# A change to a kernel

A Trainium2 kernel in raw Bass. Each change is traced through the code before it is run; then its result is given, and at the end why.

## The inputs

The reference program's inputs, by name, type and shape:

~~~text
L0_attn_x: float32 [8, 512, 128]
L0_attn_ln_g: float32 [128]
L0_attn_ln_b: float32 [128]
L0_attn_w_qkv: float32 [128, 384]
L0_attn_b_qkv: float32 [384]
L0_attn_w_rel: float32 [8, 16]
L0_attn_w_out: float32 [128, 128]
L0_attn_b_out: float32 [128]
L0_ffn_router_w: float32 [8, 128]
L0_ffn_W1: float32 [8, 128, 512]
L0_ffn_b1: float32 [8, 512]
L0_ffn_W2: float32 [8, 512, 128]
L0_ffn_b2: float32 [8, 128]
L1_attn_W_B: float32 [128, 128]
L1_attn_b_B: float32 [128]
L1_attn_W_C: float32 [128, 128]
L1_attn_b_C: float32 [128]
L1_attn_W_dt1: float32 [128, 32]
L1_attn_b_dt1: float32 [32]
L1_attn_W_dt2: float32 [32, 128]
L1_attn_b_dt2: float32 [128]
L1_attn_omega_base: float32 [128]
L1_attn_D: float32 [128]
L1_attn_W_out: float32 [128, 128]
L1_attn_b_out: float32 [128]
L1_ffn_gate_w: float32 [16, 128]
L1_ffn_w1: float32 [16, 128, 64]
L1_ffn_w2: float32 [16, 64, 128]
L1_ffn_w3: float32 [16, 128, 64]
L1_ffn_ws1: float32 [128, 128]
L1_ffn_ws2: float32 [128, 128]
L1_ffn_ws3: float32 [128, 128]
L2_attn_wq: float32 [128, 64]
L2_attn_bq: float32 [64]
L2_attn_wk: float32 [128, 64]
L2_attn_bk: float32 [64]
L2_attn_wv: float32 [128, 64]
L2_attn_bv: float32 [64]
L2_attn_wo: float32 [64, 128]
L2_attn_bo: float32 [128]
L2_ffn_Wg: float32 [128, 8]
L2_ffn_bg: float32 [8]
L2_ffn_W1: float32 [8, 128, 128]
L2_ffn_b1: float32 [8, 128]
L2_ffn_W2: float32 [8, 128, 128]
L2_ffn_b2: float32 [8, 128]
L3_attn_u: float32 [128, 16]
L3_attn_v: float32 [128, 16]
L3_attn_decay_logit: float32 [16]
L3_attn_alpha_logit: float32 [16]
L3_attn_k_base_gate_logit: float32 []
L3_attn_k_base_kernel: float32 [4]
L3_attn_proj_w: float32 [128, 128]
L3_attn_proj_b: float32 [128]
L3_attn_norm1_w: float32 [128]
L3_attn_norm2_w: float32 [128]
L3_attn_mlp_w1: float32 [128, 512]
L3_attn_mlp_b1: float32 [512]
L3_attn_mlp_w2: float32 [512, 128]
L3_attn_mlp_b2: float32 [128]
L3_ffn_wg: float32 [128, 8]
L3_ffn_W: float32 [8, 128, 128]
L3_ffn_b: float32 [8, 128]
~~~

## The kernel

This version passes the check below. Parts that the changes do not touch are left out, as marked.

~~~python
import numpy as np
import concourse.bass as bass
from concourse import mybir
from contextlib import ExitStack
FP = mybir.dt.float32
BF = mybir.dt.bfloat16
I32 = mybir.dt.int32
ACT = mybir.ActivationFunctionType
ALU = mybir.AluOpType
AX = mybir.AxisListType
B, S, D = 8, 512, 128
P = 128
NT = B * S // P
TC = S // P
# ... lines 15 to 18 left out
        sb = lambda n, s, d=FP: ctx.enter_context(nc.sbuf_tensor(n, s, d))
# ... lines 20 to 22 left out
        self.ident = sb("ident", [P, P])
# ... lines 24 to 30 left out
    def sb(self, name, shape, dt=FP):
        return self.ctx.enter_context(self.nc.sbuf_tensor(f"{self.tag}_{name}", shape, dt))
    def ps(self, name, shape=(P, 512), dt=FP):
        return self.ctx.enter_context(self.nc.psum_tensor(f"{self.tag}_{name}", list(shape), dt))
    def sem(self, name):
        handle = self.nc.alloc_semaphore(name=f"{self.tag}_{name}")
        Scope.used.append(handle)
        return handle
# ... lines 39 to 44 left out
def col(v):
    return v.rearrange("(n a) -> n a", a=1)
def normalise_and_route(nc, net, tag, w, E, lg, bias=None, kept=None, prefetch=(), fetched=None):
    with ExitStack() as ctx:
        p = Scope(nc, ctx, tag + "_nr")
        xn = [p.sb(f"xn{i}", [P, TC, D]) for i in range(B if kept is not None else 2)]
        NX = len(xn)
# ... lines 52 to 133 left out
def bcast(ap, n):
    return ap.unsqueeze(len(ap.shape)).to_broadcast(list(ap.shape) + [n])
# ... lines 136 to 176 left out
def over_tiles(v, n):
    return v.unsqueeze(1).to_broadcast([v.shape[0], n, v.shape[1]])
def prefix_steps(nc, p, E):
    tri = p.sb("tri", [P, P])
    tot, scan, one = p.sb("tot", [P, NT, E]), p.sb("scan", [P, NT, E]), p.sb("one", [P, NT])
# ... lines 182 to 190 left out
    def on_tensor(pe, net, mask):
        pe.wait_ge(tri_ready, 1)
        pe.wait_ge(mask_ready, 1)
        flat = mask.rearrange("p t e -> p (t e)")
# ... lines 195 to 215 left out
def capacity_by_probability(nc, net, r, cap, tag, ahead):
    E, TH = r.E, P // r.E
    rounds, K = 14, 4
    with ExitStack() as ctx:
        p = Scope(nc, ctx, tag + "_cap")
        key, cmp, loc = p.sb("key", [P, NT, E]), p.sb("cmp", [P, NT, E]), p.sb("loc", [P, NT, E])
        own, same = p.sb("own", [P, E]), p.sb("same", [P, TH, E])
# ... lines 223 to 228 left out
        kps, gps, eps = p.ps("kps"), p.ps("gps"), p.ps("eps")
        cps, aps = p.ps("cps", [P, K - 1]), p.ps("aps", [P, E])
# ... lines 231 to 237 left out
        flat = lambda m: m[:, :, :].rearrange("p t e -> p (t e)")
# ... lines 239 to 349 left out
def relative_attention(nc, net, d):
    a = lambda n: d[f"L0_attn_{n}"]
    HD, NH = 8, 16
# ... lines 353 to 365 left out
    with ExitStack() as ctx:
        p = Scope(nc, ctx, "a0")
        Q, K = p.sb("Q", [P, NH, S], BF), p.sb("K", [P, NH, S], BF)
# ... lines 369 to 381 left out
        f = [p.sb(f"f{t}", [P, S]) for t in "qk"]
        parts = [p.sb(f"parts{t}", [P, 3, S], BF) for t in "qk"]
# ... lines 384 to 388 left out
        aps = [p.ps(f"aps{i}") for i in range(3)]
# ... lines 390 to 402 left out
        split_done = [p.sem(f"split_{n}") for n in "qk"]
        stored = [p.sem(f"stored_{n}") for n in "qk"]
# ... lines 405 to 432 left out
        before = mps_before()
# ... lines 434 to 583 left out
        def _(pe):
# ... lines 585 to 636 left out
            def project(b):
                pe.wait_ge(otn_done, b + 1)
                claim("project", b)
                for q in range(TC):
                    last = nc.tensor.matmul(mps[:, q * P:(q + 1) * P], OTn[:, q * P:(q + 1) * P], wo[:, :],
                                            start=True, stop=True)
                last.then_inc(y_done, 1)
# ... lines 644 to 903 left out
        tid, at = p.sb("tid", [P, n_tiles]), p.sb("at", [P, NT])
# ... lines 905 to 984 left out
def tiles_by_expert(nc, net, N, expert_of, token, weights, F, fetched, n_fetched, xs, ys):
    E, W = weights.shape[1:]
    nf = F // P
    UP, DOWN, B1, B2 = 0, F, F + nf * D, F + nf * D + nf
    NB, NX = 4, 8
    with ExitStack() as ctx:
        p = Scope(nc, ctx, "m0e")
        x, y = [p.sb(f"x{i}", [P, D]) for i in range(NX)], [p.sb(f"y{i}", [P, D]) for i in range(NB)]
        two = lambda name, shape: [p.sb(f"{name}{i}", shape) for i in range(2)]
        xT, hT, ws = two("xT", [P, P]), two("hT", [P, nf, P]), [p.sb(f"ws{i}", [P, W]) for i in range(3)]
# ... lines 995 to 1117 left out
        E, _, I = f("w1").shape
# ... lines 1119 to 1137 left out
def memory_and_swiglu(nc, net, d, mw, place, ys):
# ... lines 1139 to 1141 left out
    E, _, I = f("w1").shape
# ... lines 1143 to 1150 left out
    with ExitStack() as ctx:
# ... lines 1152 to 1154 left out
        Dg, turns, half_pi, one = p.sb("Dg", [P, P]), p.sb("turns", [P, 1]), p.sb("half_pi", [P, 1]), p.sb("one", [P, S])
        back, bst0 = [p.sb(f"back{c}", [P, TC, D]) for c in range(B)], p.sb("bst0", [P, TC, 6])
        two = lambda n, s=S, q=P: [p.sb(f"{n}{i}", [q, s]) for i in range(2)]
# ... lines 1158 to 1191 left out
        here = lambda c: 0 <= c < B
# ... lines 1193 to 1249 left out
        def _(pe):
# ... lines 1251 to 1272 left out
            def outer(c):
                pe.wait_ge(r_done, c + 1)
                wait(pe, o_added, c)
                for q in range(TC):
                    tok = slice(q * P, (q + 1) * P)
# ... lines 1278 to 1444 left out
        def _(v):
            tt, ts, stt = nc.vector.tensor_tensor, nc.vector.tensor_scalar, nc.vector.scalar_tensor_tensor
# ... lines 1447 to 1603 left out
def causal_and_gelu(nc, net, d):
    a = lambda n: d[f"L2_attn_{n}"]
    H, E = a("wq").shape[1], 8
    scale = H ** -0.5
    SPLACE = ((1, 0), (2, 0), (1, P), (0, 0))
    PROB = (0, P, 3 * P, 6 * P)
    TPLACE = ((0, 0), (1, 0), (2, 0), (1, 3 * P))
    ORDER = (1, 0, 2, 3)
    with ExitStack() as ctx:
        p = Scope(nc, ctx, "c")
        two = lambda n, s, q=P, t=FP: [p.sb(f"{n}{i}", [q, *s], t) for i in range(2)]
# ... lines 1615 to 1619 left out
        rows = nc.dram_tensor("choice_rows", (B, E, S), FP, kind="Internal").ap()
        std = p.sb("std", [P, NT])
        xn1, xc, qk, kT, V = two("xn1", [TC, D]), two("xc", [S]), two("qk", [S]), two("kT", [S], H), two("V", [TC, H])
# ... lines 1623 to 1636 left out
        rest_zeroed = p.sem("rest_zeroed")
        scale_set, bias_scaled, bvb_done, bc_ready, bc_done = (
            p.sem(n) for n in ("scale_set", "bias_scaled", "bvb_done", "bc_ready", "bc_done"))
        std_done, xn1_done, x1_turned, xc_done, qk_ready, qk_done, k_moved, v_ready, v_done = (
            p.sem(n) for n in ("std_done", "xn1_done", "x1_turned", "xc_done", "qk_ready", "qk_done", "k_moved", "v_ready",
# ... lines 1642 to 1644 left out
        x_biased, o_added, measured, std1_done, xn2_done, x2_turned, xT_done = (
            p.sem(n) for n in ("x_biased", "o_added", "measured", "std1_done", "xn2_done", "x2_turned", "xT_done"))
# ... lines 1647 to 1651 left out
        def here(c):
            return 0 <= c < B
        def wait_for(eng, sem, c, each=1):
            n = each * (min(c, B - 1) + 1)
            if n > 0:
                eng.wait_ge(sem, n)
        tiles = lambda c: slice(TC * c, TC * (c + 1))
        tok = lambda k: slice(k * P, (k + 1) * P)
# ... lines 1660 to 1662 left out
        def _(sp):
            def move_keys(c):
                sp.wait_ge(qk_done, c + 1)
                wait_for(sp, s_ready, c - 2, TC)
                sp.dma_start(kT[c % 2][:, :], qk[c % 2][H:2 * H, :]).then_inc(k_moved, 16)
            def spread_choice(c):
                sp.wait_ge(ohT_done, c + 1)
                sp.dma_start(rows[c, :, :], ohT[c % 2][0:E, :]).then_inc(row_stored, 16)
# ... lines 1671 to 1673 left out
                for i in range(E // 2):
                    sp.dma_start(G[c % 2][:, 2 * i:2 * i + 2, :],
                                 rows[c, 2 * i:2 * i + 2, :].unsqueeze(0).to_broadcast([P, 2, S])).then_inc(G_loaded[i], 16)
            sp.dma_start(wqk[:, 0:H], a("wq")).then_inc(qk_loaded, 16)
            sp.dma_start(wqk[:, H:2 * H], a("wk")).then_inc(qk_loaded, 16)
            sp.dma_start(qkb[0:H, :], col(a("bq"))).then_inc(qk_loaded, 16)
            sp.dma_start(qkb[H:2 * H, :], col(a("bk"))).then_inc(qk_loaded, 16)
            sp.dma_start(wv[:, :], a("wv")).then_inc(v_loaded, 16)
            sp.dma_start(wo[:, :], a("wo")).then_inc(o_loaded, 16)
            sp.dma_start(bv[:, :], col(a("bv"))).then_inc(o_loaded, 16)
            sp.dma_start(bo[:, :], row(a("bo")).to_broadcast([P, D])).then_inc(o_loaded, 16)
            sp.dma_start(wg[:, :], d["L2_ffn_Wg"]).then_inc(g_loaded, 16)
            sp.dma_start(bg[:, :], row(d["L2_ffn_bg"]).to_broadcast([P, E])).then_inc(g_loaded, 16)
# ... lines 1687 to 1689 left out
            sp.wait_ge(rest_zeroed, 1)
# ... lines 1691 to 1697 left out
        def _(pool):
            def add_bias(c):
                pool.wait_ge(xn1_done, c + 1)
                xt = net.x[:, tiles(c), :]
                nc.gpsimd.tensor_tensor(xt, xt, over_tiles(bc[:, :], TC), ALU.add).then_inc(x_biased, 1)
# ... lines 1703 to 1719 left out
            nc.gpsimd.memset(b2[:, :], 0.0).then_inc(rest_zeroed, 1)
# ... lines 1721 to 1728 left out
        def _(pe):
# ... lines 1730 to 1743 left out
            def scores(c):
                pe.wait_ge(qk_done, c + 1)
                pe.wait_ge(k_moved, 16 * (c + 1))
                wait_for(pe, PT_done, c - 1)
                for q in ORDER:
                    bank, off = SPLACE[q]
# ... lines 1750 to 1752 left out
            def turn_prob(c):
                pe.wait_ge(p_done, c + 1)
                for k in range(TC):
                    bank, off = TPLACE[k]
# ... lines 1757 to 1768 left out
            def project(c):
                pe.wait_ge(z_done, c + 1)
                for k in range(TC):
                    last = nc.tensor.matmul(ups[:, tok(k)], zT[c % 2][:, tok(k)], wo[:, :], start=True, stop=True)
                last.then_inc(o_ready, 1)
            def turn_second(c):
                pe.wait_ge(xn2_done, c + 1)
                wait_for(pe, qk_done, c + 1)
# ... lines 1777 to 1865 left out
        def _(act):
            def copy_weighed(c):
                act.wait_ge(z_ready, c + 1)
                wait_for(act, o_ready, c - 2)
                nc.scalar.activation(zT[c % 2][:, :], ups[0:H, :], ACT.Copy).then_inc(z_done, 1)
            def gelu(c, e):
                u = E * c + e
                act.wait_ge(up_done, u + 1)
                if e == 0:
                    wait_for(act, y_done, c - 2)
                nc.scalar.activation(h[c % 2][:, e, :], hps[u % 2][:, :], ACT.Gelu, bias=b1[:, e:e + 1]).then_inc(h_done, 1)
            def copy_first(c):
                act.wait_ge(x1_turned, c + 1)
                wait_for(act, v_ready, c - 2)
                nc.scalar.activation(xc[c % 2][:, :], tps[:, :], ACT.Copy).then_inc(xc_done, 1)
            def copy_queries_and_keys(c):
# ... lines 1882 to 1884 left out
                nc.scalar.activation(qk[c % 2][:, :], tps[:, :], ACT.Identity, scale=qks[:, :],
                                     bias=qkb[:, :]).then_inc(qk_done, 1)
            def copy_values(c):
                act.wait_ge(v_ready, c + 1)
                wait_for(act, z_ready, c - 2)
                nc.scalar.activation(V[c % 2][:, :, :].rearrange("p a b -> p (a b)"), ups[:, 0:TC * H],
                                     ACT.Copy).then_inc(v_done, 1)
# ... lines 1892 to 1896 left out
            def exponentials(c):
# ... lines 1898 to 1900 left out
                for q in ORDER:
                    bank, off = SPLACE[q]
# ... lines 1903 to 1906 left out
            def copy_choice(c):
                act.wait_ge(oh_turned, c + 1)
                act.wait_ge(rest_zeroed, 1)
                wait_for(act, row_stored, c - 2, 16)
                wait_for(act, y_done, c - 2)
                nc.scalar.activation(ohT[c % 2][0:E, :], ups[0:E, :], ACT.Copy).then_inc(ohT_done, 1)
# ... lines 1913 to 1942 left out
        def _(v):
            tt, ts, stt = nc.vector.tensor_tensor, nc.vector.tensor_scalar, nc.vector.scalar_tensor_tensor
            def normal_first(c):
                wait_for(v, x1_turned, c - 2)
                for k in range(TC):
                    n = TC * c + k
                    last = ts(xn1[c % 2][:, k, :], net.x[:, n, :], net.stat[:, n, 0:1], net.rstd[:, n:n + 1],
                              ALU.subtract, ALU.mult)
                last.then_inc(xn1_done, 1)
            def maxima(c):
                wait_for(v, p_done, c - 2)
                for i, q in enumerate(ORDER):
                    bank, off = SPLACE[q]
                    v.wait_ge(s_ready, TC * c + (1, 3, 3, 4)[i])
                    dg = sps[bank][:, off + q * P:off + (q + 1) * P]
                    tt(dg, dg, mask[:, :], ALU.add)
                v.drain()
                for q in ORDER:
                    bank, off = SPLACE[q]
                    last = nc.vector.tensor_reduce(nb[c % 2][:, q:q + 1], sps[bank][:, off:off + (q + 1) * P], AX.X, ALU.max,
                                                   negate=True)
                last.then_inc(nb_done, 1)
            def copy_prob(c):
                v.wait_ge(p_turned, c + 1)
                wait_for(v, z_ready, c - 2)
                for k in range(TC):
                    bank, off = TPLACE[k]
                    last = nc.vector.tensor_copy(PT[k][c % 2][:, :], sps[bank][:, off:off + (TC - k) * P])
                last.then_inc(PT_done, 1)
            def add_attention(c):
                v.wait_ge(o_ready, c + 1)
                v.wait_ge(p_done, c + 1)
                v.wait_ge(x_biased, c + 1)
                nc.vector.reciprocal(ri[c % 2][:, :], sums[c % 2][:, :])
                v.drain()
                for k in range(TC):
                    xt = net.x[:, TC * c + k, :]
                    last = stt(xt, ups[:, tok(k)], ri[c % 2][:, k:k + 1], xt, ALU.mult, ALU.add)
# ... lines 1981 to 1989 left out
            def normal_second(c):
# ... lines 1991 to 1994 left out
                for k in range(TC):
                    n = TC * c + k
                    last = ts(xn2[c % 2][:, k, :], net.x[:, n, :], net.stat[:, n, 0:1], std1[c % 2][:, k:k + 1],
# ... lines 1998 to 2003 left out
            def choose(c):
                v.wait_ge(lg_ready, c + 1)
                wait_for(v, oh_turned, c - 2)
                tt(lg[c % 2][:, :, :], ups[:, 0:TC * E].rearrange("p (t e) -> p t e", e=E), over_tiles(bg[:, :], TC),
# ... lines 2008 to 2010 left out
            def add_output(c):
                v.wait_ge(y_done, c + 1)
                xt = net.x[:, tiles(c), :]
                tt(xt, xt, yps[:, :, :], ALU.add).then_inc(y_added, 1)
            def keep_chosen(c, e):
                v.wait_ge(h_done, E * c + e + 1)
                v.wait_ge(G_loaded[e // 2], 16 * (c + 1))
                tt(h[c % 2][:, e, :], h[c % 2][:, e, :], G[c % 2][:, e, :], ALU.mult).then_inc(vector_kept, 1)
# ... lines 2019 to 2031 left out
            tt(qkb[:, :], qkb[:, :], qks[:, :], ALU.mult).then_inc(bias_scaled, 1)
            v.wait_ge(o_loaded, 48)
            nc.vector.tensor_copy(bvb[:, :], bv[:, :].to_broadcast([H, P])).then_inc(bvb_done, 1)
            v.wait_ge(mask_ready, 1)
            for s in steps:
# ... lines 2037 to 2054 left out
                if s + 2 == 0:
                    v.wait_ge(bc_ready, 1)
                    tt(bc[:, :], ups[:, 0:D], bo[:, :], ALU.add).then_inc(bc_done, 1)
# ... lines 2058 to 2066 left out
                if here(s + 2):
                    copy_prob(s + 2)
def decay_and_mlp(nc, net, d, wg, E, lg):
    a = lambda n: d[f"L3_attn_{n}"]
# ... lines 2071 to 2077 stand in the diff
        p = Scope(nc, ctx, "d")
# ... lines 2079 to 2085 stand in the diff
        dcol, gP = p.sb("dcol", [ST + R, 1]), p.sb("gP", [ST + R, 1])
        tab, causal = p.sb("tab", [P, 2 * (NB + 1), R]), p.sb("causal", [P, P])
# ... lines 2088 to 2118 stand in the diff
            p.sem(n) for n in ("measured", "std3_done", "xn3_done", "x3_turned", "xT_done", "lg_done", "lg_taken"))
        block = ctx.enter_context(nc.Block())
        def here(c):
            return 0 <= c < B
        def wait_for(eng, sem, c, each=1):
            n = each * (min(c, B - 1) + 1)
            if n > 0:
                eng.wait_ge(sem, n)
        tiles = lambda c: slice(TC * c, TC * (c + 1))
        tok = lambda k: slice(k * P, (k + 1) * P)
        steps = range(-2, B + 1)
        @block.sync
        def _(sp):
            sp.dma_start(dcol[ST:ST + R, :], col(a("decay_logit"))).then_inc(tab_loaded, 16)
            sp.dma_start(dlb[:, :], row(a("decay_logit")).to_broadcast([P, R])).then_inc(tab_loaded, 16)
# ... lines 2134 to 2143 stand in the diff
            sp.dma_start(w1[:, :], a("mlp_w1")).then_inc(mlp_loaded, 16)
            sp.dma_start(b1[:, :], a("mlp_b1")).then_inc(mlp_loaded, 16)
            sp.dma_start(w2[:, :, :], a("mlp_w2").rearrange("(g f) d -> f g d", f=P)).then_inc(mlp_loaded, 16)
            sp.dma_start(wr[:, :], wg).then_inc(wr_loaded, 16)
        @block.gpsimd
        def _(pool):
            def residual(c):
                pool.wait_ge(hn_done, c + 1)
                wait_for(pool, xn2_done, c - 3)
                hc = h[c % 3]
                nc.gpsimd.tensor_tensor(hc[:, :, :], hn[c % 3][:, :, :], bcast(back[:, tiles(c)], D),
                                        ALU.mult).then_inc(h_scaled, 1)
                pool.wait_ge(h_scaled, c + 1)
# ... lines 2157 to 2162 stand in the diff
                xt = net.x[:, tiles(c), :]
                nc.gpsimd.tensor_tensor(xt, xt, h[c % 3][:, :, :], ALU.add).then_inc(x_ready, 1)
            nc.gpsimd.memset(tiny[:, :], EPS_RMS * LN_EPS).then_inc(tiny_set, 1)
            io = dict(allow_small_or_imprecise_dtypes=True)
            nc.gpsimd.iota(tab[:, 0:NB, :], pattern=[[-SUB, NB], [0, R]], base=0, channel_multiplier=1, **io)
            nc.gpsimd.iota(tab[:, NB, :], pattern=[[0, R]], base=0, channel_multiplier=1, **io)
            nc.gpsimd.iota(tab[:, NB + 1:2 * NB + 1, :], pattern=[[SUB, NB], [0, R]], base=0, channel_multiplier=-1, **io)
            nc.gpsimd.iota(tab[:, 2 * NB + 1, :], pattern=[[0, R]], base=P, channel_multiplier=-1, **io).then_inc(counted, 1)
            nc.gpsimd.memset(causal[:, :], 1.0).then_inc(counted, 1)
# ... lines 2172 to 2177 stand in the diff
                                    base=0, pattern=[[-SUB, NB], [0, R]], channel_multiplier=1).then_inc(masked, 1)
            pool.wait_ge(masked, 1)
            nc.gpsimd.affine_select(out=own, in_=own, compare_op=ALU.is_ge, fill=0.0,
# ... lines 2181 to 2189 stand in the diff
        def _(pe):
            def turn_first(c):
                pe.wait_ge(hn_done, c + 1)
                wait_for(pe, xT_done, c - 4)
# ... lines 2194 to 2246 stand in the diff
                for k in range(TC):
                    last = nc.tensor.transpose(qps[:, tok(k)], xn2[c % 2][:, k, :], net.ident[:, :])
                last.then_inc(x2_turned, 1)
            def up(c, f):
                n = NF * c + f
                if f == 0:
                    pe.wait_ge(x2T_done, c + 1)
                if n >= 2:
                    pe.wait_ge(gelu_done, n - 1)
                nc.tensor.matmul(ups[n % 2][:, :], w1[:, tok(f)], x2T[c % 2][:, :], start=True, stop=True).then_inc(up_done, 1)
            def down(c, k):
                if k == 0:
                    pe.wait_ge(gelu_done, NF * (c + 1))
                    wait_for(pe, x_added, c - 1)
                for f in range(NF):
                    last = nc.tensor.matmul(yps[:, k, :], hb[c % 2][:, f, tok(k)], w2[:, f, :],
                                            start=(f == 0), stop=(f == NF - 1))
                if k == TC - 1:
                    last.then_inc(y_done, 1)
            def turn_third(c):
                pe.wait_ge(xn3_done, c + 1)
                wait_for(pe, hT_done, c + 3)
                for k in range(TC):
                    last = nc.tensor.transpose(tps[:, tok(k)], xn3[c % 2][:, k, :], net.ident[:, :])
# ... lines 2271 to 2277 stand in the diff
                last.then_inc(lg_done, 1)
            for s in steps:
                if here(s + 1):
# ... lines 2281 to 2287 left out
                if here(s):
                    if s == 0:
                        pe.wait_ge(mlp_loaded, 64)
                    up(s, 0)
# ... lines 2292 to 2312 stand in the diff
                if here(s - 1):
                    if s - 1 == 0:
                        pe.wait_ge(wr_loaded, 16)
# ... lines 2316 to 2318 left out
                    down(s, 3)
        @block.scalar
        def _(act):
# ... lines 2322 to 2327 stand in the diff
                wait_for(act, up_done, c - 2, NF)
# ... lines 2329 to 2335 stand in the diff
                wait_for(act, xn3_done, c - 2)
                nc.scalar.activation(std3[c % 2][:, :], net.stat[:, tiles(c), 1], ACT.Sqrt,
                                     bias=net.epst[:, 0:1]).then_inc(std3_done, 1)
            def gelu(c, f):
                n = NF * c + f
                act.wait_ge(up_done, n + 1)
                if f == 0:
                    wait_for(act, y_done, c - 2)
                nc.scalar.activation(hb[c % 2][:, f, :], ups[n % 2][:, :], ACT.Gelu_apprx_tanh,
                                     bias=b1[:, f:f + 1]).then_inc(gelu_done, 1)
# ... lines 2346 to 2355 stand in the diff
            def root_second(c):
                act.wait_ge(h2_done, c + 1)
                wait_for(act, xn2_done, c - 2)
# ... lines 2359 to 2363 left out
            act.wait_ge(tiny_set, 1)
            nc.scalar.activation(std[:, :], net.stat[:, :, 1], ACT.Sqrt, bias=net.epst[:, 0:1]).then_inc(root_done, 1)
            nc.scalar.activation(std1[:, :], net.stat[:, :, 1], ACT.Sqrt, bias=tiny[:, :],
                                 scale=1.0 + EPS_RMS).then_inc(root_done, 1)
            act.wait_ge(tab_loaded, 80)
            for t in (dlb[:, :], alb[:, :], gate[:, :], dcol[ST:ST + R, :]):
# ... lines 2370 to 2373 left out
            nc.scalar.activation(dcol[ST:ST + R, :], dcol[ST:ST + R, :], ACT.Ln)
            nc.scalar.activation(dlb[:, :], dlb[:, :], ACT.Ln).then_inc(ln_done, 1)
            act.wait_ge(grown, 1)
            nc.scalar.activation(tab[:, :, :], tab[:, :, :], ACT.Exp)
            nc.scalar.activation(gP[ST:ST + R, :], dcol[ST:ST + R, :], ACT.Exp, scale=float(P)).then_inc(exp_done, 1)
            for s in steps:
                if here(s + 1):
                    copy_factors(s + 1)
                if here(s):
                    if s == 0:
                        act.wait_ge(mlp_loaded, 64)
                    copy_second(s)
                if here(s + 2) and s + 2 > 0:
                    copy_first(s + 2)
# ... lines 2388 to 2399 stand in the diff
                    root_second(s + 1)
        @block.vector
        def _(v):
# ... lines 2403 to 2409 stand in the diff
                    last = ts(hn[c % 3][:, k, :], net.x[:, n, :], net.stat[:, n, 0:1], s1[:, n:n + 1],
# ... lines 2411 to 2420 stand in the diff
            def spread_factors(c):
                wait_for(v, qk_turned, c - 2)
                wait_for(v, in_done, c - 2)
                v.wait_ge(rn_rooted, c + 1)
                ts(rn[c % 2][:, :, :], rn[c % 2][:, :, :], 1e-8, None, ALU.max)
# ... lines 2426 to 2461 stand in the diff
                nc.vector.reciprocal(r2[c % 2][:, :], ss[c % 2][:, :])
                v.drain()
                v.wait_ge(x_ready, c + 1)
                tt(xn2[c % 2][:, :, :], h[c % 3][:, :, :], bcast(r2[c % 2][:, :], D), ALU.mult).then_inc(xn2_done, 1)
            def add_output(c):
                v.wait_ge(y_done, c + 1)
                v.wait_ge(x_ready, c + 1)
                xt = net.x[:, tiles(c), :]
                tt(xt, xt, yps[:, :, :], ALU.add).then_inc(x_added, 1)
# ... lines 2471 to 2478 left out
            def normal_third(c):
# ... lines 2480 to 2483 left out
                for k in range(TC):
                    n = TC * c + k
                    last = ts(xn3[c % 2][:, k, :], net.x[:, n, :], net.stat[:, n, 0:1], std3[c % 2][:, k:k + 1],
                              ALU.subtract, ALU.mult)
                last.then_inc(xn3_done, 1)
            def take_logits(c):
                v.wait_ge(lg_done, c + 1)
                nc.vector.tensor_copy(flat(lg[:, tiles(c), :]), small[:, 0:TC * E]).then_inc(lg_taken, 1)
            v.wait_ge(root_done, 2)
            nc.vector.reciprocal(s1[:, :], std1[:, :])
            nc.vector.reciprocal(std[:, :], std[:, :])
# ... lines 2495 to 2502 stand in the diff
            v.wait_ge(sig_done, 1)
            ts(dcol[ST:ST + R, :], dcol[ST:ST + R, :], 0.15, 1.0, ALU.max, ALU.min)
            ts(dlb[:, :], dlb[:, :], 0.15, 1.0, ALU.max, ALU.min).then_inc(clipped, 1)
            ts(ker[:, :], ker[:, :], gate[:, :], None, ALU.mult)
            v.drain()
            ts(G0[:, :], net.ident[:, :], ker[:, 0:1], None, ALU.mult)
            ts(G1[:, :], net.ident[:, 0:K - 1], 0.0, None, ALU.mult)
# ... lines 2510 to 2521 stand in the diff
                if here(s - 1):
                    add_output(s - 1)
                if here(s + 1):
# ... lines 2525 to 2554 left out
def moe_linear_products(nc, net, d, r, E, out):
    HALF = E // 2
    with ExitStack() as ctx:
# ... lines 2558 to 2581 left out
        def _(pe):
            def turn_gates(c):
                if c >= 1:
                    pe.wait_ge(gT_done, c)
                nc.tensor.transpose(tps[0:TC * E, 0:P], r.gate[:, TC * c:TC * (c + 1), :].rearrange("p a b -> p (a b)"),
                                    net.ident[:, :]).then_inc(turned, 1)
# ... lines 2588 to 2615 left out
        def _(act):
            def keep_gates(c):
# ... lines 2618 to 2620 left out
                nc.scalar.activation(gT[c % 2][:, :], tps[0:TC * E, 0:P], ACT.Copy).then_inc(gT_done, 1)
            keep_gates(0)
            for t in range(NT):
# ... lines 2624 to 2626 left out
                for e in range(HALF, E):
                    last = nc.scalar.activation(s[t % 3][:, e - HALF, :], yps[t % 3][:, e, :], ACT.Copy,
# ... lines 2629 to 2663 left out
        net = Net(nc, ctx)
# ... lines 2665 to 2727 left out
~~~

## The check

Each version is built for the chip and then run in the instruction-level simulator with its race detector on. The run must end, and the outputs must be finite and agree with the reference within bounds. A version can fail by a data race, a semaphore race, a deadlock, NaN or inf, wrong values, a read of memory that it has not written, or a refusal by the build. The simulator fills memory that was never written with NaN and refuses most reads of bytes that still belong to an earlier tile.

## Change 1, to the kernel above

~~~diff
--- before.py
+++ after.py
@@ -2071,7 +2071,8 @@
     R, K, F = a("u").shape[1], a("k_base_kernel").shape[0], a("mlp_w1").shape[1]
     SUB = 32
     NB, NF = P // SUB, F // P
-    QR, ST = NB * R, 64
+    QR, ST, PREV = NB * R, 64, 96
+    W = 2 * R + D
     EPS_RMS = 1e-6
     assert QR <= ST
     with ExitStack() as ctx:
@@ -2079,7 +2080,7 @@
         two = lambda n, s, q=P: [p.sb(f"{n}{i}", [q, *s]) for i in range(2)]
         std, s1, std1, back = p.sb("std", [P, NT]), p.sb("s1", [P, NT]), p.sb("std1", [P, NT]), p.sb("back", [P, NT])
         tiny, n1, n2 = p.sb("tiny", [P, 1]), p.sb("n1", [P, 1]), p.sb("n2", [P, 1])
-        uv, proj = p.sb("uv", [P, 2 * R]), p.sb("proj", [P, D])
+        wide = p.sb("wide", [P, W])
         pb, mb, wr = p.sb("pb", [P, D]), p.sb("mb", [P, D]), p.sb("wr", [P, E])
         w1, w2, b1 = p.sb("w1", [P, F]), p.sb("w2", [P, NF, D]), p.sb("b1", [P, NF])
         dlb, alb, gate, ker = p.sb("dlb", [P, R]), p.sb("alb", [P, R]), p.sb("gate", [P, 1]), p.sb("ker", [P, K])
@@ -2088,31 +2089,31 @@
         G0, G1 = p.sb("G0", [P, P]), p.sb("G1", [P, K - 1])
         hn = [p.sb(f"hn{i}", [P, TC, D]) for i in range(3)]
         h = [p.sb(f"h{i}", [P, TC, D]) for i in range(3)]
-        hT, qk, sq = two("hT", [S]), two("qk", [TC, 2 * R]), two("sq", [TC, 2 * R])
+        hT, hq, sq = two("hT", [S]), two("hq", [TC, W]), two("sq", [TC, 2 * R])
         rn, Q5, K5 = two("rn", [TC, 2]), two("Q5", [TC, NB + 1, R]), two("K5", [TC, NB + 1, R])
         qn = two("qn", [TC, 2 * R])
-        QT, KT = two("QT", [S], ST + R), two("KT", [S], ST)
-        AT, SS, T = two("AT", [S]), two("SS", [TC, D], ST + R), two("T", [S])
+        QT, KT = two("QT", [S]), two("KT", [S])
+        AT, SS = two("AT", [S]), two("SS", [TC, D])
         junk, ss, r2 = p.sb("junk", [P, TC, D]), two("ss", [TC]), two("r2", [TC])
         xn2, x2T, hb = two("xn2", [TC, D]), two("x2T", [S]), two("hb", [NF, S])
         bst, std3, xn3 = two("bst", [TC, 6]), two("std3", [TC]), two("xn3", [TC, D])
         tps, qps, kps = p.ps("tps"), p.ps("qps"), p.ps("kps")
         small, aps, yps = p.ps("small"), p.ps("aps"), p.ps("yps", [P, TC, D])
         ups = [p.ps(f"ups{i}") for i in range(2)]
-        tab_loaded, uv_loaded, proj_loaded, pb_loaded, mlp_loaded, wr_loaded = (
-            p.sem(n) for n in ("tab_loaded", "uv_loaded", "proj_loaded", "pb_loaded", "mlp_loaded", "wr_loaded"))
+        tab_loaded, wide_loaded, pb_loaded, mlp_loaded, wr_loaded = (
+            p.sem(n) for n in ("tab_loaded", "wide_loaded", "pb_loaded", "mlp_loaded", "wr_loaded"))
         counted, sig_done, clipped, ln_done, grown, exp_done, tab_scaled, masked, tab_ready = (
             p.sem(n) for n in ("counted", "sig_done", "clipped", "ln_done", "grown", "exp_done", "tab_scaled", "masked",
                                "tab_ready"))
-        tiny_set, root_done, back_done, uv_scaled, conv_ready = (
-            p.sem(n) for n in ("tiny_set", "root_done", "back_done", "uv_scaled", "conv_ready"))
-        hn_done, h_turned, hT_done, uv_done, qk_squared, rn_rooted, qk_done = (
-            p.sem(n) for n in ("hn_done", "h_turned", "hT_done", "uv_done", "qk_squared", "rn_rooted", "qk_done"))
-        qk_turned, QT_done, KT_done, in_done, AT_done, SS_done, dec_done, T_done, proj_done = (
-            p.sem(n) for n in ("qk_turned", "QT_done", "KT_done", "in_done", "AT_done", "SS_done", "dec_done", "T_done",
-                               "proj_done"))
-        qk_taken, h_scaled, h_ready, h2_done, x_biased, x_ready = (
-            p.sem(n) for n in ("qk_taken", "h_scaled", "h_ready", "h2_done", "x_biased", "x_ready"))
+        tiny_set, root_done, back_done, wide_scaled, conv_ready, rest_zeroed = (
+            p.sem(n) for n in ("tiny_set", "root_done", "back_done", "wide_scaled", "conv_ready", "rest_zeroed"))
+        hn_done, h_turned, hT_done, hq_ready, hq_done, qk_squared, rn_rooted, qk_done = (
+            p.sem(n) for n in ("hn_done", "h_turned", "hT_done", "hq_ready", "hq_done", "qk_squared", "rn_rooted", "qk_done"))
+        qk_turned, QT_done, KT_done, st_done, in_done, in_taken, AT_done, SS_done, prev_done, dec_done = (
+            p.sem(n) for n in ("qk_turned", "QT_done", "KT_done", "st_done", "in_done", "in_taken", "AT_done", "SS_done",
+                               "prev_done", "dec_done"))
+        h_scaled, h_ready, h2_done, x_biased, x_ready = (
+            p.sem(n) for n in ("h_scaled", "h_ready", "h2_done", "x_biased", "x_ready"))
         r2_rooted, xn2_done, x2_turned, x2T_done, up_done, gelu_done, y_done, x_added = (
             p.sem(n) for n in ("r2_rooted", "xn2_done", "x2_turned", "x2T_done", "up_done", "gelu_done", "y_done", "x_added"))
         measured, std3_done, xn3_done, x3_turned, xT_done, lg_done, lg_taken = (
@@ -2134,10 +2135,10 @@
             sp.dma_start(alb[:, :], row(a("alpha_logit")).to_broadcast([P, R])).then_inc(tab_loaded, 16)
             sp.dma_start(gate[:, :], row(a("k_base_gate_logit")).to_broadcast([P, 1])).then_inc(tab_loaded, 16)
             sp.dma_start(ker[:, :], row(a("k_base_kernel")).to_broadcast([P, K])).then_inc(tab_loaded, 16)
-            sp.dma_start(n1[:, :], col(a("norm1_w"))).then_inc(uv_loaded, 16)
-            sp.dma_start(uv[:, 0:R], a("u")).then_inc(uv_loaded, 16)
-            sp.dma_start(uv[:, R:2 * R], a("v")).then_inc(uv_loaded, 16)
-            sp.dma_start(proj[:, :], a("proj_w")).then_inc(proj_loaded, 16)
+            sp.dma_start(n1[:, :], col(a("norm1_w"))).then_inc(wide_loaded, 16)
+            sp.dma_start(wide[:, 0:R], a("u")).then_inc(wide_loaded, 16)
+            sp.dma_start(wide[:, R:2 * R], a("v")).then_inc(wide_loaded, 16)
+            sp.dma_start(wide[:, 2 * R:W], a("proj_w")).then_inc(wide_loaded, 16)
             sp.dma_start(pb[:, :], row(a("proj_b")).to_broadcast([P, D])).then_inc(pb_loaded, 16)
             sp.dma_start(mb[:, :], row(a("mlp_b2")).to_broadcast([P, D])).then_inc(pb_loaded, 16)
             sp.dma_start(n2[:, :], col(a("norm2_w"))).then_inc(mlp_loaded, 16)
@@ -2157,6 +2158,12 @@
                 nc.gpsimd.tensor_tensor(hc[:, :, :], hc[:, :, :], over_tiles(pb[:, :], TC), ALU.add).then_inc(h_ready, 1)
                 xt = net.x[:, tiles(c), :]
                 nc.gpsimd.tensor_tensor(xt, xt, over_tiles(mb[:, :], TC), ALU.add).then_inc(x_biased, 1)
+            def keep_previous(c):
+                pool.wait_ge(hq_done, 2 * c + 2)
+                wait_for(pool, dec_done, c - 2)
+                pool.wait_ge(x_biased, c + 1)
+                nc.gpsimd.tensor_copy(SS[c % 2][PREV:P, 1:TC, :], hq[c % 2][PREV:P, 0:TC - 1, 2 * R:W]).then_inc(prev_done, 1)
+                pool.wait_ge(prev_done, c + 1)
             def add_residual(c):
                 pool.wait_ge(h2_done, c + 1)
                 pool.wait_ge(x_biased, c + 1)
@@ -2172,6 +2179,11 @@
             pool.wait_ge(counted, 2)
             nc.gpsimd.affine_select(out=causal[:, :], in_=causal[:, :], compare_op=ALU.is_ge, fill=0.0,
                                     base=0, pattern=[[1, P]], channel_multiplier=-1).then_inc(counted, 1)
+            for i in range(2):
+                nc.gpsimd.memset(QT[i][:, :], 0.0)
+                nc.gpsimd.memset(KT[i][:, :], 0.0)
+                last = nc.gpsimd.memset(SS[i][:, :, :], 0.0)
+            last.then_inc(rest_zeroed, 1)
             pool.wait_ge(tab_scaled, 1)
             own = tab[:, 0:NB, :]
             nc.gpsimd.affine_select(out=own, in_=own, compare_op=ALU.is_ge, fill=0.0,
@@ -2181,9 +2193,11 @@
                                     base=SUB - 1, pattern=[[SUB, NB], [0, R]], channel_multiplier=-1).then_inc(tab_ready, 1)
             pool.wait_ge(pb_loaded, 32)
             pool.wait_ge(back_done, 1)
+            pool.wait_ge(rest_zeroed, 1)
             for s in steps:
                 if here(s + 2):
                     residual(s + 2)
+                    keep_previous(s + 2)
                 if here(s + 1):
                     add_residual(s + 1)
         @block.tensor
@@ -2194,53 +2208,52 @@
                 for k in range(TC):
                     last = nc.tensor.transpose(tps[:, tok(k)], hn[c % 3][:, k, :], net.ident[:, :])
                 last.then_inc(h_turned, 1)
-            def project_uv(c):
+            def project_wide(c):
                 pe.wait_ge(hT_done, c + 1)
-                wait_for(pe, SS_done, c - 1)
-                for k in range(TC):
-                    last = nc.tensor.matmul(small[:, 2 * R * k:2 * R * (k + 1)], hT[c % 2][:, tok(k)], uv[:, :],
+                wait_for(pe, in_taken, c - 1)
+                wait_for(pe, x2T_done, c - 2)
+                for k in range(TC):
+                    bank = aps if k < 2 else qps
+                    last = nc.tensor.matmul(bank[:, W * (k % 2):W * (k % 2 + 1)], hT[c % 2][:, tok(k)], wide[:, :],
                                             start=True, stop=True)
-                last.then_inc(uv_done, 1)
+                    if k % 2 == 1:
+                        last.then_inc(hq_ready, 1)
             def turn_factors(c):
                 pe.wait_ge(qk_done, c + 1)
                 wait_for(pe, x2T_done, c - 2)
-                wait_for(pe, T_done, c - 1)
+                pe.wait_ge(hq_done, 2 * c + 2)
                 for k in range(TC):
                     nc.tensor.transpose(qps[0:QR + R, tok(k)], Q5[c % 2][:, k, :, :].rearrange("p b r -> p (b r)"),
                                         net.ident[:, :])
+                wait_for(pe, h2_done, c - 1)
                 for k in range(TC):
                     last = nc.tensor.transpose(kps[0:QR, tok(k)], K5[c % 2][:, k, 0:NB, :].rearrange("p b r -> p (b r)"),
                                                net.ident[:, :])
                 last.then_inc(qk_turned, 1)
             def inside(c):
+                wait_for(pe, SS_done, c - 1)
                 wait_for(pe, lg_taken, c - 3)
                 for k in range(TC - 1):
-                    nc.tensor.matmul(small[ST:ST + R, tok(k)], K5[c % 2][:, k, NB, :], hn[c % 3][:, k, :],
-                                     start=True, stop=True)
+                    last = nc.tensor.matmul(small[ST:ST + R, tok(k)], K5[c % 2][:, k, NB, :], hq[c % 2][:, k, 2 * R:W],
+                                            start=True, stop=True)
+                last.then_inc(st_done, 1)
                 pe.wait_ge(QT_done, c + 1)
                 pe.wait_ge(KT_done, c + 1)
-                wait_for(pe, h2_done, c - 1)
-                for k in range(TC):
-                    last = nc.tensor.matmul(aps[:, tok(k)], KT[c % 2][0:QR, tok(k)], QT[c % 2][0:QR, tok(k)],
+                for k in range(TC):
+                    last = nc.tensor.matmul(aps[:, tok(k)], KT[c % 2][:, tok(k)], QT[c % 2][:, tok(k)],
                                             start=True, stop=True)
                 last.then_inc(in_done, 1)
             def across(c):
                 pe.wait_ge(AT_done, c + 1)
                 pe.wait_ge(SS_done, c + 1)
-                for k in range(TC):
-                    last = nc.tensor.matmul(kps[:, tok(k)], hn[c % 3][:, k, :], AT[c % 2][:, tok(k)], start=True,
+                pe.wait_ge(prev_done, c + 1)
+                for k in range(TC):
+                    last = nc.tensor.matmul(kps[:, tok(k)], AT[c % 2][:, tok(k)], hq[c % 2][:, k, 2 * R:W], start=True,
                                             stop=(k == 0))
                     if k > 0:
-                        nc.tensor.matmul(kps[:, k * P:k * P + K - 1], hn[c % 3][:, k - 1, :], G1[:, :],
-                                         start=False, stop=False)
-                        last = nc.tensor.matmul(kps[:, tok(k)], SS[c % 2][ST:ST + R, k, :], QT[c % 2][ST:ST + R, tok(k)],
+                        last = nc.tensor.matmul(kps[:, tok(k)], QT[c % 2][:, tok(k)], SS[c % 2][:, k, :],
                                                 start=False, stop=True)
                 last.then_inc(dec_done, 1)
-            def project(c):
-                pe.wait_ge(T_done, c + 1)
-                for k in range(TC):
-                    last = nc.tensor.matmul(aps[:, tok(k)], T[c % 2][:, tok(k)], proj[:, :], start=True, stop=True)
-                last.then_inc(proj_done, 1)
             def turn_second(c):
                 pe.wait_ge(xn2_done, c + 1)
                 wait_for(pe, QT_done, c + 1)
@@ -2271,7 +2284,7 @@
                 last.then_inc(x3_turned, 1)
             def logits(c):
                 pe.wait_ge(xT_done, c + 1)
-                wait_for(pe, qk_taken, c + 3)
+                wait_for(pe, SS_done, c + 2)
                 for k in range(TC):
                     last = nc.tensor.matmul(small[:, E * k:E * (k + 1)], net.xT[:, c * S + k * P:c * S + (k + 1) * P], wr[:, :],
                                             start=True, stop=True)
@@ -2292,21 +2305,15 @@
                     up(s, 1)
                 if here(s + 2):
                     if s + 2 == 0:
-                        pe.wait_ge(uv_scaled, 1)
-                    project_uv(s + 2)
+                        pe.wait_ge(wide_scaled, 1)
+                    project_wide(s + 2)
                 if here(s):
                     up(s, 2)
                     up(s, 3)
                 if here(s + 1):
-                    if s + 1 == 0:
-                        pe.wait_ge(conv_ready, 1)
                     across(s + 1)
                 if here(s - 1):
                     turn_third(s - 1)
-                if here(s + 1):
-                    if s + 1 == 0:
-                        pe.wait_ge(uv_scaled, 2)
-                    project(s + 1)
                 if here(s):
                     down(s, 0)
                     down(s, 1)
@@ -2322,6 +2329,8 @@
             def copy_factors(c):
                 act.wait_ge(qk_turned, c + 1)
                 wait_for(act, dec_done, c - 2)
+                if c == 0:
+                    act.wait_ge(conv_ready, 1)
                 nc.scalar.activation(QT[c % 2][0:QR + R, :], qps[0:QR + R, :], ACT.Copy).then_inc(QT_done, 1)
             def copy_second(c):
                 act.wait_ge(x2_turned, c + 1)
@@ -2329,7 +2338,7 @@
                 nc.scalar.activation(x2T[c % 2][:, :], qps[:, :], ACT.Identity, scale=n2[:, :]).then_inc(x2T_done, 1)
             def copy_first(c):
                 act.wait_ge(h_turned, c + 1)
-                wait_for(act, uv_done, c - 2)
+                wait_for(act, hq_ready, c - 2, 2)
                 nc.scalar.activation(hT[c % 2][:, :], tps[:, :], ACT.Copy).then_inc(hT_done, 1)
             def root_third(c):
                 act.wait_ge(measured, c + 1)
@@ -2346,10 +2355,14 @@
             def root_factors(c):
                 act.wait_ge(qk_squared, c + 1)
                 nc.scalar.activation(rn[c % 2][:, :, :], rn[c % 2][:, :, :], ACT.Sqrt).then_inc(rn_rooted, 1)
-            def copy_mixed(c):
-                act.wait_ge(dec_done, c + 1)
-                wait_for(act, proj_done, c - 2)
-                nc.scalar.activation(T[c % 2][:, :], kps[:, :], ACT.Copy).then_inc(T_done, 1)
+            def copy_wide(c):
+                wait_for(act, dec_done, c - 2)
+                wait_for(act, qk_done, c - 2)
+                wait_for(act, prev_done, c - 2)
+                for q, bank in enumerate((aps, qps)):
+                    act.wait_ge(hq_ready, 2 * c + q + 1)
+                    nc.scalar.activation(hq[c % 2][:, 2 * q:2 * q + 2, :].rearrange("p a b -> p (a b)"), bank[:, 0:2 * W],
+                                         ACT.Copy).then_inc(hq_done, 1)
             def copy_third(c):
                 act.wait_ge(x3_turned, c + 1)
                 nc.scalar.activation(net.xT[:, c * S:(c + 1) * S], tps[:, :], ACT.Copy).then_inc(xT_done, 1)
@@ -2388,12 +2401,15 @@
                 if here(s - 1):
                     root_third(s - 1)
                 if here(s):
-                    for f in range(NF):
-                        gelu(s, f)
+                    gelu(s, 0)
+                    gelu(s, 1)
+                if here(s + 2):
+                    copy_wide(s + 2)
+                if here(s):
+                    gelu(s, 2)
+                    gelu(s, 3)
                 if here(s + 2):
                     root_factors(s + 2)
-                if here(s + 1):
-                    copy_mixed(s + 1)
                 if here(s - 1):
                     copy_third(s - 1)
                 if here(s + 1):
@@ -2403,7 +2419,7 @@
             tt, ts, stt = nc.vector.tensor_tensor, nc.vector.tensor_scalar, nc.vector.scalar_tensor_tensor
             flat = lambda t: t.rearrange("p a b -> p (a b)")
             def normal_first(c):
-                wait_for(v, dec_done, c - 3)
+                wait_for(v, h_turned, c - 3)
                 wait_for(v, h_scaled, c - 3)
                 for k in range(TC):
                     n = TC * c + k
@@ -2411,10 +2427,9 @@
                               ALU.subtract, ALU.mult)
                 last.then_inc(hn_done, 1)
             def take_factors(c):
-                v.wait_ge(uv_done, c + 1)
-                nc.vector.tensor_copy(flat(qk[c % 2][:, :, :]), small[:, 0:TC * 2 * R]).then_inc(qk_taken, 1)
-                v.drain()
-                tt(sq[c % 2][:, :, :], qk[c % 2][:, :, :], qk[c % 2][:, :, :], ALU.mult)
+                v.wait_ge(hq_done, 2 * c + 2)
+                qk = hq[c % 2][:, :, 0:2 * R]
+                tt(sq[c % 2][:, :, :], qk, qk, ALU.mult)
                 v.drain()
                 nc.vector.tensor_reduce(rn[c % 2][:, :, :], sq[c % 2][:, :, :].rearrange("p t (s r) -> p t s r", s=2), AX.X,
                                         ALU.add).then_inc(qk_squared, 1)
@@ -2426,36 +2441,38 @@
                 v.drain()
                 nc.vector.reciprocal(rn[c % 2][:, :, :], rn[c % 2][:, :, :])
                 v.drain()
-                tt(qn[c % 2][:, :, :].rearrange("p t (s r) -> p (t s) r", s=2),
-                   qk[c % 2][:, :, :].rearrange("p t (s r) -> p (t s) r", s=2),
-                   bcast(rn[c % 2][:, :, :].rearrange("p t s -> p (t s)"), R), ALU.mult)
-                v.drain()
-                wide = [P, TC, NB + 1, R]
-                tt(Q5[c % 2][:, :, :, :], qn[c % 2][:, :, 0:R].unsqueeze(2).to_broadcast(wide),
-                   tab[:, 0:NB + 1, :].unsqueeze(1).to_broadcast(wide), ALU.mult)
-                tt(K5[c % 2][:, :, :, :], qn[c % 2][:, :, R:2 * R].unsqueeze(2).to_broadcast(wide),
-                   tab[:, NB + 1:2 * (NB + 1), :].unsqueeze(1).to_broadcast(wide), ALU.mult).then_inc(qk_done, 1)
+                tt(qn[c % 2][:, :, :].rearrange("p t (s r) -> p t s r", s=2),
+                   hq[c % 2][:, :, 0:2 * R].rearrange("p t (s r) -> p t s r", s=2),
+                   bcast(rn[c % 2][:, :, :], R), ALU.mult)
+                v.drain()
+                full = [P, TC, NB + 1, R]
+                tt(Q5[c % 2][:, :, :, :], qn[c % 2][:, :, 0:R].unsqueeze(2).to_broadcast(full),
+                   tab[:, 0:NB + 1, :].unsqueeze(1).to_broadcast(full), ALU.mult)
+                tt(K5[c % 2][:, :, :, :], qn[c % 2][:, :, R:2 * R].unsqueeze(2).to_broadcast(full),
+                   tab[:, NB + 1:2 * (NB + 1), :].unsqueeze(1).to_broadcast(full), ALU.mult).then_inc(qk_done, 1)
             def copy_keys(c):
                 v.wait_ge(qk_turned, c + 1)
                 nc.vector.tensor_copy(KT[c % 2][0:QR, :], kps[0:QR, :]).then_inc(KT_done, 1)
             def inside(c):
+                state, rows = SS[c % 2], slice(ST, ST + R)
+                wait_for(v, dec_done, c - 2)
+                v.wait_ge(st_done, c + 1)
+                nc.vector.tensor_copy(state[rows, 1, :], small[rows, tok(0)])
+                v.drain()
+                stt(state[rows, 2, :], state[rows, 1, :], gP[rows, :], small[rows, tok(1)], ALU.mult, ALU.add)
+                v.drain()
+                stt(state[rows, 3, :], state[rows, 2, :], gP[rows, :], small[rows, tok(2)], ALU.mult,
+                    ALU.add).then_inc(SS_done, 1)
                 v.wait_ge(in_done, c + 1)
-                wait_for(v, dec_done, c - 2)
-                state, rows = SS[c % 2], slice(ST, ST + R)
-                nc.vector.tensor_copy(state[rows, 1, :], small[rows, tok(0)])
                 tt(AT[c % 2][:, :].rearrange("j (t i) -> j t i", i=P), aps[:, :].rearrange("j (t i) -> j t i", i=P),
-                   over_tiles(causal[:, :], TC), ALU.mult)
+                   over_tiles(causal[:, :], TC), ALU.mult).then_inc(in_taken, 1)
                 v.drain()
                 tt(AT[c % 2][:, :].rearrange("j (t i) -> j t i", i=P), AT[c % 2][:, :].rearrange("j (t i) -> j t i", i=P),
                    over_tiles(G0[:, :], TC), ALU.add).then_inc(AT_done, 1)
-                stt(state[rows, 2, :], state[rows, 1, :], gP[rows, :], small[rows, tok(1)], ALU.mult, ALU.add)
-                v.drain()
-                stt(state[rows, 3, :], state[rows, 2, :], gP[rows, :], small[rows, tok(2)], ALU.mult,
-                    ALU.add).then_inc(SS_done, 1)
             def add_mixed(c):
-                v.wait_ge(proj_done, c + 1)
+                v.wait_ge(dec_done, c + 1)
                 v.wait_ge(h_ready, c + 1)
-                tt(flat(h[c % 3][:, :, :]), flat(h[c % 3][:, :, :]), aps[:, :], ALU.add).then_inc(h2_done, 1)
+                tt(flat(h[c % 3][:, :, :]), flat(h[c % 3][:, :, :]), kps[:, :], ALU.add).then_inc(h2_done, 1)
             def normal_second(c):
                 v.wait_ge(r2_rooted, c + 1)
                 wait_for(v, x2_turned, c - 2)
@@ -2495,8 +2512,8 @@
             v.drain()
             tt(back[:, :], std1[:, :], std[:, :], ALU.mult).then_inc(back_done, 1)
             normal_first(0)
-            v.wait_ge(uv_loaded, 48)
-            ts(uv[:, :], uv[:, :], n1[:, :], None, ALU.mult).then_inc(uv_scaled, 1)
+            v.wait_ge(wide_loaded, 64)
+            ts(wide[:, :], wide[:, :], n1[:, :], None, ALU.mult).then_inc(wide_scaled, 1)
             v.wait_ge(counted, 3)
             ts(tab[:, 0:NB, :], tab[:, 0:NB, :], 0.0, float(SUB - 1), ALU.max, ALU.min)
             ts(tab[:, NB + 1:2 * NB + 1, :], tab[:, NB + 1:2 * NB + 1, :], float(1 - SUB), None, ALU.max)
@@ -2510,12 +2527,15 @@
             for t in range(1, K):
                 v.drain()
                 stt(G0[:, t:P], net.ident[:, 0:P - t], ker[:, t:t + 1], G0[:, t:P], ALU.mult, ALU.add)
-                last = stt(G1[:, 0:t], net.ident[:, P - t:P], ker[:, t:t + 1], G1[:, 0:t], ALU.mult, ALU.add)
-            last.then_inc(conv_ready, 1)
+                stt(G1[:, 0:t], net.ident[:, P - t:P], ker[:, t:t + 1], G1[:, 0:t], ALU.mult, ALU.add)
             v.wait_ge(ln_done, 1)
             tt(tab[:, :, :], tab[:, :, :], over_tiles(dlb[:, :], 2 * (NB + 1)), ALU.mult).then_inc(grown, 1)
-            v.wait_ge(proj_loaded, 16)
-            ts(proj[:, :], proj[:, :], n1[:, :], None, ALU.mult).then_inc(uv_scaled, 1)
+            v.wait_ge(rest_zeroed, 1)
+            v.drain()
+            for i in range(2):
+                for k in range(1, TC):
+                    last = nc.vector.tensor_copy(QT[i][PREV:P, k * P:k * P + K - 1], G1[PREV:P, :])
+            last.then_inc(conv_ready, 1)
             v.wait_ge(exp_done, 1)
             tt(tab[:, 0:NB + 1, :], tab[:, 0:NB + 1, :], over_tiles(alb[:, :], NB + 1), ALU.mult).then_inc(tab_scaled, 1)
             for s in steps:
~~~

### Trace

1. Hunks in order.
 - Constants: `PREV` = 96, `W` = 2R+D. `uv`, `proj` merge into `wide`.
 - Buffers: `qk`, `T` go, `hq` [P,TC,W] comes; `QT`, `KT`, `SS` grow to 128 partitions.
 - Semaphores renamed; `rest_zeroed`, `hq_ready`, `hq_done`, `st_done`, `in_taken`, `prev_done` are new.
 - sync: four loads count on `wide_loaded`.
 - gpsimd: `keep_previous`; zeroing of `QT`, `KT`, `SS`.
 - tensor: `project_wide` into `aps`/`qps`; new waits in `turn_factors`, `inside`, `logits`; `across` with swapped operands; `project` removed.
 - scalar: `copy_wide` replaces `copy_mixed`; `copy_factors` waits `conv_ready`.
 - vector: `take_factors`, `spread_factors`, `inside`, `add_mixed`, set-up copies of `G1` into `QT`.

2. Shapes and space. `assert QR <= ST` gives 4R ≤ 64. With R = 16, W = 160, two products fill 320 of 512 fp32 columns, so each matmul of `project_wide` stays in one bank. SBUF: `wide` 640 B replaces 128+512. `hq` takes 2×2560 B; `qk` 2×512 and `T` 2×2048 go. Net change zero. Semaphores grow by one.

3. Is the new algebra the old one? Before, `hn` was mixed and then multiplied by scaled `proj`; now `hq[..., 2R:W]` is hn times n1·proj_w first, and mixing is linear over tokens. `matmul(kps[:, tok(k)], AT[..], hq[..])` gives out[i,d] = Σ_j AT[j,i]·hw[j,d], tokens on partitions. `add_mixed` adds `kps` to `flat(h)`, which has tokens on partitions and (t,d) free. The layouts agree.

4. The second matmul contracts all 128 rows of `QT` and `SS`. Rows 0–63: `QT` holds factors, `SS` is zero. Rows 64–79: state. Rows 80–95: both zero. Rows 96–127: `G1` against the previous block, since `SS[PREV:P, 1:TC]` receives `hq[PREV:P, 0:TC-1]`. G1's entries lie in rows from P−t up, t ≤ K−1, so K−1 ≤ 32 is needed. The `aps` product uses 128 rows of `KT`, whose rows from QR up stay zero, so `QT`'s other rows contribute nothing.

5. Are the zeros written before every read? The gpsimd memsets stand before `pool.wait_ge(tab_scaled, 1)`, so vector's wait on `rest_zeroed` needs nothing from vector first except what `counted` already had. The Skill's GPSIMD page says a core takes its next instruction after its share of the last, and completion needs all eight cores; the last memset's increment therefore covers the earlier ones. Vector then drains and writes `QT[i][PREV:P, ...]`; `copy_factors(0)` waits `conv_ready`; `QT_done` carries that to tensor. `KT` is written by vector after its wait. `SS` is written by vector and by gpsimd, which also waits `rest_zeroed`. `across` waits both `SS_done` and `prev_done`. All bytes are covered.

6. `wide`: four DMAs, 64, matches `v.wait_ge(wide_loaded, 64)`. One multiply scales all W columns, then `wide_scaled` 1 releases `project_wide(0)`. The old second count is gone with `project`.

7. Bank `aps`. Trip s=-1: `turn_factors(0)` waits `hq_done` 2, so `copy_wide(0)` has read `aps` before `inside(0)` writes it. `project_wide(1)` waits `in_taken` 1, set by the multiply that reads `aps`. Middle, s=3: `project_wide(5)` waits `in_taken` 5, chunk 4. Last, `project_wide(7)` at s=5 waits 7. Ordered.

8. Bank `qps` has three users. At s=-1, `project_wide(1)` has no `x2T_done` wait (c−2 = −1); is `copy_factors(0)` still reading? Vector's `in_taken` 1 follows `in_done` 1, and tensor's `inside(0)` waited `QT_done` 1, so that read is over. At s=0, `turn_second(0)` waits `QT_done` 2 and `project_wide(2)` waits `x2T_done` 1; at s=1 `turn_factors(2)` waits `hq_done` 6. At s=7 only `turn_second(7)` remains, with `QT_done` 8. `copy_wide` reads `aps` while tensor may be filling `qps`: different banks, and each half has its own `hq_ready` count, 2c+1 and 2c+2, right for a queue on which the TensorE page says matmuls complete in program order.

9. Bank `kps`. `turn_factors(c)` now waits `h2_done` through c−1 before the key transposes, matching the new reader `add_mixed`. `across(c)` follows the `KT_done` wait. Within `across`, each block's first matmul has start=True; clearing the bank's bits touches earlier blocks already summed, and the partner matmul follows at once. No partial sum is lost.

10. Bank `small`. Uses left: states and logits. `inside(c)` waits `SS_done` c−1 and `lg_taken` c−3; at s=3, `inside(4)` needs `lg_taken` 2, from `logits(1)` at s=2. `logits(s-1)` needs `SS_done` through s+1: s=1 gives 3, s=8 clamps to 8. Vector reads `small` only between those points.

11. Reuse of SBUF. `hq[c % 2]` is overwritten after `dec_done`, `qk_done` and `prev_done` of c−2: readers tensor, vector and gpsimd. `hT` waits `hq_ready` 2(c−1). `hn` is now read by tensor only in `turn_first`, hence `h_turned` c−3; gpsimd's read is `h_scaled`. `SS` and `AT` on vector wait `dec_done` c−2, now at the top. `K5` still waits `in_done` c−2.

12. Operands. gpsimd touches only SBUF in its new copy. `SS[PREV:P]` has 32 partitions from 96. The vector `stt` inputs `state`, `gP`, `small` all start at 64 with one PSUM input; drains stand between dependent state steps, and between the two `AT` steps. `take_factors` reads an SBUF view twice. The local `wide` became `full`, so the outer tensor is not shadowed.

13. Could the queues lock? Scalar at s: `gelu(s,1)`, `copy_wide(s+2)`, `gelu(s,2)`. Tensor: `up(s,1)`, `project_wide(s+2)`, `up(s,2)`. Compatible, since `project_wide` needs `copy_first(s+2)` and `copy_second(s)`, both earlier on scalar. gpsimd: `keep_previous(s+2)` stands ahead of `add_residual(s+1)`; it needs `copy_wide(s+2)`, which rests on `x_ready` of s only, given in the previous trip, and on `inside(s+1)`, which needs no residual of s+1. `across(s+1)` needs `prev_done` s+2, given one trip earlier. Start: `keep_previous(0)` needs `copy_wide(0)`, needing `wide_scaled` and `hT_done`; no cycle.

14. Vector's loop order stands in left-out lines. `turn_factors(s+1)` now needs `add_mixed(s)`, so that call must stand before `copy_keys(s+1)`. Printed lines show `root_second(s)` on scalar waiting `h2_done` before `copy_factors(s+1)`, which puts `add_mixed(s)` before vector's `inside(s+1)`; the finer position is left out.

15. Weighing: no fault follows from the printed lines. The riskiest new access is `project_wide` writing `qps` between two other users; `wait_for(pe, x2T_done, c - 2)` with `in_taken` closes it, and `pe.wait_ge(hq_done, 2 * c + 2)` closes the far side. Remaining doubt is the unseen vector order and K. The forecast is a pass.

Verdict before the run: it passes the check (chance of passing: 86 in 100).

### Result

The version passed the check. It also gave the right result on a Trainium2 chip.

## Why change 1 passed

A near version failed with a data race:

~~~text
RaceCondition: Serialization hazard (Pool instruction with Q7 core 6 reading SBUF partitions 96-111 then Pool instruction with Q7 core 0 reading SBUF partitions 96-111): the earlier instruction is Pool instruction #580 and engine Pool is only synchronized with Pool instructions through #578 when the current instruction issues; two Q7 cores both reading, or both writing, the same 16 SBUF partitions at the same time can corrupt data and hang the Pool engine (seen on trn2 hardware). Make the Pool engine wait for the earlier instruction's completion before it issues the current one.
Earlier instruction:
[cut]
~~~

From that version to this one:

~~~diff
--- before.py
+++ after.py
@@ -2162,5 +2162,7 @@
                 pool.wait_ge(hq_done, 2 * c + 2)
                 wait_for(pool, dec_done, c - 2)
+                pool.wait_ge(x_biased, c + 1)
                 nc.gpsimd.tensor_copy(SS[c % 2][PREV:P, 1:TC, :], hq[c % 2][PREV:P, 0:TC - 1, 2 * R:W]).then_inc(prev_done, 1)
+                pool.wait_ge(prev_done, c + 1)
             def add_residual(c):
                 pool.wait_ge(h2_done, c + 1)
~~~

The place most easily broken is Pool's new copy in `keep_previous`. The message gives the rule: two Q7 cores both reading, or both writing, the same 16 SBUF partitions at once can corrupt data and hang Pool. Cores count from an operand's start partition. The copy starts at `PREV` = 96, so core 0 serves partitions 96–111. Pool's adds in `residual` start at 0, where core 6 serves them. The GPSIMD page says Pool's program order is no barrier between cores.

The near version lacked two waits. Its message names core 6, then core 0, on partitions 96–111, with #580 as the earlier instruction and Pool synchronized only through #578. Likely #580 is the `x_biased` add, directly ahead of the copy; the message does not print the names. Here `pool.wait_ge(x_biased, c + 1)` waits for that add. A core takes its next instruction after its share of the last, so each core has finished its share of the earlier adds too.

`pool.wait_ge(prev_done, c + 1)` guards the other side: the next Pool instruction starts at 0 again, and its core 6 could meet the copy's core 0. The printed part of the near version's message does not show that pair; removing this wait alone is not run.

The trace in hindsight. The forecast was right, but the main risk went untested. Step 12 passed the Pool copy for its memory and its 32 partitions from 96, and never asked which Q7 cores serve them. Step 13 treated `keep_previous` only as a possible deadlock. Step 15's "The riskiest new access is `project_wide`" misses the place where the near version failed; the two Pool waits are never named as closers. Steps 7 to 11 do close the bank and buffer reuse; their counts hold on recount. Step 2 takes R = 16, step 4 leaves K open, step 14 rests on unseen vector order, and the place of `logits` in step 10 rests on left-out lines of tensor's loop. The pass settles those doubts for this check.

To carry over. When a change adds a Pool instruction whose operand starts at a partition other than 0, map its Q7 cores from that start. Then, where another Pool instruction before it or after it has a different core reading, or writing, the same 16 partitions as it does, look for a completion wait or an explicit drain on Pool between the two.
